# A change to a kernel

A Trainium2 kernel in raw Bass. Each change is traced through the code before it is run; then its result is given, and at the end why.

## The inputs

From the reference program:

~~~python
kernel_name = 'mk_prb_d1_jaxref_r8_b86ce2'
_drawn_inputs = setup_inputs
def setup_inputs(seed: int=0):
    np.random.seed(seed)
    _w = jnp.asarray
    def _L0_attn_setup():
        import jax, jax.numpy as jnp
        import numpy as np
        LN_EPS = 1e-05
        DENOM_EPS = 1e-06
        NUM_HEADS = 16
        def _layer_norm(x, gamma, beta):
            mu = jnp.mean(x, axis=-1, keepdims=True)
            var = jnp.mean(jnp.square(x - mu), axis=-1, keepdims=True)
            return (x - mu) * jax.lax.rsqrt(var + LN_EPS) * gamma + beta
        key = jax.random.key(seed)
        k1, k2, k3 = jax.random.split(key, 3)
        B, L, D = (4, 512, 128)
        x = jax.random.normal(k1, (B, L, D), dtype=jnp.float32)
        gamma = jnp.ones((D,), dtype=jnp.float32)
        beta = jnp.zeros((D,), dtype=jnp.float32)
        Wqkv = jax.random.normal(k2, (D, 3 * D), dtype=jnp.float32) / np.sqrt(D)
        Wout = jax.random.normal(k3, (D, D), dtype=jnp.float32) / np.sqrt(D)
        return {'x': x, 'gamma': gamma, 'beta': beta, 'Wqkv': Wqkv, 'Wout': Wout}
    _L0_attn_in = _L0_attn_setup()
    def _L0_ffn_setup():
        import jax, jax.numpy as jnp
        import numpy as np
        B, C, D = (2, 256, 128)
        I = 256
        E, K = (8, 2)
        CF = 1.25
        key = jax.random.key(seed)
        k1, k2, k3, k4 = jax.random.split(key, 4)
        scale = 0.02
        return {'hidden_states': jax.random.normal(k1, (B, C, D), jnp.float32), 'Wg': jax.random.normal(k2, (E, D), jnp.float32) * scale, 'W1': jax.random.normal(k3, (E, D, 2 * I), jnp.float32) * scale, 'W2': jax.random.normal(k4, (E, I, D), jnp.float32) * scale}
    _L0_ffn_in = _L0_ffn_setup()
    _d = {'L0_attn_x': _L0_attn_in['x'], 'L0_attn_gamma': _L0_attn_in['gamma'], 'L0_attn_beta': _L0_attn_in['beta'], 'L0_attn_Wqkv': _L0_attn_in['Wqkv'], 'L0_attn_Wout': _L0_attn_in['Wout'], 'L0_ffn_Wg': _L0_ffn_in['Wg'], 'L0_ffn_W1': _L0_ffn_in['W1'], 'L0_ffn_W2': _L0_ffn_in['W2']}
    _x0 = _d['L0_attn_x']
    _d['L0_attn_x'] = jax.random.normal(jax.random.fold_in(jax.random.key(seed), 1), (2, 1024, 128), dtype=_x0.dtype)
    del _x0
    return _d
def setup_inputs(seed=0):
    import zlib
    import numpy as np
    out = dict(_drawn_inputs(seed))
    spreads = {'L0_attn_gamma': (1.0, 0.6), 'L0_attn_beta': (0.0, 0.492)}
    factors = {'L0_ffn_Wg': 8.0, 'L0_ffn_W1': 8.0, 'L0_ffn_W2': 8.0}
    for name, (base, spread) in spreads.items():
        noise = np.random.default_rng([zlib.crc32(name.encode()), seed]).standard_normal(out[name].shape)
        drawn = base * np.exp(spread * noise) if base else spread * noise
        out[name] = jnp.asarray(drawn.astype(out[name].dtype))
    for name, factor in factors.items():
        out[name] = (out[name] * factor).astype(out[name].dtype)
    return out
~~~

## The kernel

This version passes the check below. Parts that the changes do not touch are left out, as marked.

~~~python
from contextlib import ExitStack
import concourse.bass as bass
from concourse import mybir
F32 = mybir.dt.float32
F32R = mybir.dt.float32r
F16 = mybir.dt.float16
BF16 = mybir.dt.bfloat16
I32 = mybir.dt.int32
ALU = mybir.AluOpType
ACT = mybir.ActivationFunctionType
AX = mybir.AxisListType
P = 128
LN_EPS = 1e-5
DENOM_EPS = 1e-6
HEADS = 16
TOP_K = 2
CAPACITY_FACTOR = 1.25
GROUP = 4
DENSE = 1
EARLY = 2
KV_LAG = 4
RESULTS_AT = 2
PIECE_SPOTS = 6
W1_IN_QKV = {1: 1, 3: 2, 5: 3}
W1_IN_STEP = {(0, 0): 4, (0, 1): 5, (1, 0): 6, (1, 1): 7}
LOW_IN_STEP = {(0, 0): 1, (0, 1): 2, (1, 0): 3, (1, 1): 4, (3, 1): 5, (5, 1): 6, (7, 1): 7}
DROPPED = 8192.0
PARTS = ((0, 3), (3, 2))
TOKEN, RANKS, GATES, ROW = 128, 129, 131, 136
def moe_attention_block(nc, x, gamma, beta, wqkv, wout, wg_t, w1, w2, out):
    B, L, D = x.shape
    N = B * L
    E, _, F2 = w1.shape
    F = F2 // 2
    T = N // P
    G = T // GROUP
    TB = L // P
    CAP = int(N * TOP_K * CAPACITY_FACTOR / E)
    ST = CAP // P
    R = E - DENSE
    RT = R * ST
    HD = D // HEADS
    FC = F // P
    QKV = 3 * D
    KVW = D + HEADS
    assert D == P and CAP % P == 0 and sum(n for _, n in PARTS) == ST and N <= 2048 and FC == 2
    assert TOKEN == D and DENSE == 1 and R % 2 == 1
    routed_steps = [(e, j0, nj) for e in range(DENSE, E) for j0, nj in PARTS]
    all_token_steps = [(e, g * GROUP, GROUP, None) for e in range(DENSE) for g in range(G)]
    steps = all_token_steps[EARLY:] + [(e, j0, nj, r) for r, (e, j0, nj) in enumerate(routed_steps)]
    S = len(steps)
    step_of_routed = [s for s in range(S) if steps[s][3] is not None]
    U = T // 2
    pieces = [[("queries", g)] for g in range(G)]
    for u in range(U + 2):
        pieces.append(([("transposes", u - 1)] if 0 <= u - 1 < U else [])
                      + ([("numerators", u)] if u < U else [])
                      + ([("projection", u - 2)] if u >= 2 else []))
    spots = [(s, c, i) for s in range(S) for c in range(FC) for i in range(2)]
    pieces_at = {}
    for i, piece in enumerate(pieces):
        pieces_at.setdefault(spots[i * PIECE_SPOTS // len(pieces)], []).extend(piece)
    sum_tiles, sums_with = [], {}
    def note_sum(name, tiles):
        sum_tiles.append(tiles)
        sums_with[name] = len(sum_tiles)
    for i in range(EARLY):
        for j in range(GROUP):
            note_sum(("early", i), (all_token_steps[i][1] + j,))
    for s in range(S):
        for c in range(FC):
            for i in range(2):
                for kind, u in pieces_at.get((s, c, i), []):
                    if kind == "projection":
                        note_sum((kind, u), (2 * u, 2 * u + 1))
        if s >= 1 and steps[s - 1][3] is None:
            for j in range(GROUP):
                note_sum(("step", s - 1), (steps[s - 1][1] + j,))
    for side in (1, 0):
        for g in range(G):
            note_sum(("routed", side, g), tuple(range(g * GROUP, (g + 1) * GROUP)))
    def earlier_sum(index, tiles):
        return max([i + 1 for i in range(index) if set(sum_tiles[i]) & set(tiles)], default=0)
    x_tiles = x.rearrange("b (t p) d -> p (b t) d", p=P)
    out_tiles = out.rearrange("b (t p) d -> p (b t) d", p=P)
    x_slots = nc.dram_tensor("x_slots", [R * CAP, ROW], F32).ap()
    x_slots_tiles = x_slots.rearrange("(r j p) w -> p r j w", p=P, j=ST)
    y_sums = [nc.dram_tensor(f"y_sums{i}", [N + CAP, D], F32).ap() for i in range(2)]
    y_sums_tiles = [y.rearrange("(t p) d -> p t d", p=P) for y in y_sums]
    with ExitStack() as ctx:
        def sb(name, shape, dt=F32):
            return ctx.enter_context(nc.sbuf_tensor(name, shape, dt))
        def sem(name):
            return ctx.enter_context(nc.semaphore(name))
        xs = sb("xs", [P, T, D])
        acc = xs
        xa = sb("xa", [P, T, ROW])
        xn = xa[:, :, 0:D]
        xT_hi = sb("xT_hi", [P, N], F32R)
        xT_lo = sb("xT_lo", [P, N], F32R)
        w1_raw = sb("w1_raw", [P, E, F2])
        w1_hi = sb("w1_hi", [P, E, F2], F32R)
        w1_lo = sb("w1_lo", [P, E, F2], F32R)
        w2_sb = sb("w2_sb", [P, E, FC, D])
        wqkv_sb = sb("wqkv_sb", [P, QKV])
        wqkv_hi = sb("wqkv_hi", [P, QKV], F32R)
        wqkv_lo = sb("wqkv_lo", [P, QKV], F32R)
        wout_sb = sb("wout_sb", [P, D])
        wg_sb = sb("wg_sb", [P, E])
        gamma_sb = sb("gamma_sb", [P, 1])
        beta_sb = sb("beta_sb", [P, 1])
        bias = sb("bias", [P, QKV])
        ident = sb("ident", [P, P])
        earlier = sb("earlier", [P, P], BF16)
        ones_bf = sb("ones_bf", [P, P], BF16)
        head_block = sb("head_block", [P, D])
        head_cols = sb("head_cols", [P, HEADS])
        first_slot = sb("first_slot", [P, T, E])
        rank = sb("rank", [P, T, E])
        vacant = sb("vacant", [P, ST, ROW])
        zeros = sb("zeros", [P, D])
        eps = sb("eps", [P, 1])
        minus_one = sb("minus_one", [P, 1])
        unused = sb("unused", [P, 1])
        stats = sb("stats", [P, T, 6])
        mv = sb("mv", [P, T, 2])
        std1 = sb("std1", [P, T])
        inv1 = sb("inv1", [P, T])
        nmi = sb("nmi", [P, T])
        var2 = sb("var2", [P, T])
        std2 = sb("std2", [P, T])
        inv2 = sb("inv2", [P, T])
        rest = sb("rest", [P, T, E])
        eq = sb("eq", [P, T, E])
        chosen = sb("chosen", [P, TOP_K, T, E])
        top = [sb(f"top{k}", [P, T]) for k in range(TOP_K)]
        gap = sb("gap", [P, T])
        gap_exp = sb("gap_exp", [P, T])
        gate_sum = sb("gate_sum", [P, T])
        gate0 = sb("gate0", [P, T])
        assigned = sb("assigned", [P, T, E], BF16)
        kept = sb("kept", [P, T])
        slot_all = sb("slot_all", [P, T, E])
        drop = sb("drop", [P, T, E])
        picked = sb("picked", [P, TOP_K, T, E])
        slot = sb("slot", [P, TOP_K, T])
        slot_i = sb("slot_i", [P, TOP_K, T], I32)
        gate_dense = sb("gate_dense", [P, T])
        gate_part = sb("gate_part", [P, T])
        gate_pair = sb("gate_pair", [P, RT, TOP_K])
        gate_slot = sb("gate_slot", [P, RT])
        rows = sb("rows", [P, RT, ROW])
        xg_hi = [sb(f"xg_hi{i}", [P, 3 * P], F32R) for i in range(2)]
        xg_lo = [sb(f"xg_lo{i}", [P, 3 * P], F32R) for i in range(2)]
        y_early = sb("y_early", [P, EARLY, GROUP * P])
        gelu = [sb(f"gelu{i}", [P, GROUP * P]) for i in range(2)]
        hid = [sb(f"hid{i}", [P, FC, GROUP * P]) for i in range(2)]
        pre = sb("pre", [P, T, 2 * D])
        wqkv_g, beta_cols = (pre[:, 0:2, :].rearrange("p t n -> p (t n)")[:, a:b] for a, b in ((0, QKV), (QKV, QKV + P)))
        xT = pre[:, T // 2:T, :].rearrange("p t n -> p (t n)")
        val = sb("val", [P, T, D + 2])
        expo = sb("expo", [P, T, 2 * D])
        qT = sb("qT", [P, N])
        state = [sb(f"state{b}", [P, KVW]) for b in range(B)]
        den = sb("den", [P, 2, HEADS])
        den_inv = sb("den_inv", [P, 2, HEADS])
        att = [sb(f"att{i}", [P, 2, D]) for i in range(2)]
        v_bias = [att[b][:, 0, :] for b in range(B)]
        attT = [sb(f"attT{i}", [P, 2 * P]) for i in range(2)]
        fetched = expo[:, :, :].rearrange("p (k h) c -> p k (h c)", k=2).rearrange("p k (t d) -> p k t d", d=D)
        bank_x = [ctx.enter_context(nc.psum_tensor(f"bank_x{i}", [P, 512], F32)) for i in range(2)]
        bank_h = [ctx.enter_context(nc.psum_tensor(f"bank_h{i}", [P, 512], F32)) for i in range(4)]
        bank_y = ctx.enter_context(nc.psum_tensor("bank_y", [P, 512], F32))
        bank_a = ctx.enter_context(nc.psum_tensor("bank_a", [P, 512], F32))
        x_in = [sem(f"x_in{g}") for g in range(G)]
        small_in = sem("small_in")
        w1_in = [sem(f"w1_in{i}") for i in range(E // 2)]
        w2_in = [sem(f"w2_in{i}") for i in range(2)]
        vacant_stored = sem("vacant_stored")
        zeros_stored = sem("zeros_stored")
        rows_out = sem("rows_out")
        rows_in = [sem(f"rows_in{e}") for e in range(R)]
        y_added = [sem(f"y_added{i}") for i in range(2)]
        fetched_in = [[sem(f"fetched_in{i}_{g}") for g in range(G)] for i in range(2)]
        out_stored = sem("out_stored")
        ident_ready = sem("ident_ready")
        vacant_ready = sem("vacant_ready")
        zeros_ready = sem("zeros_ready")
        const_ready = sem("const_ready")
        pool_step = sem("pool_step")
        dve_step = sem("dve_step")
        eps_ready = sem("eps_ready")
        mv_ready = sem("mv_ready")
        std1_ready = sem("std1_ready")
        nmi_ready = sem("nmi_ready")
        xn_ready = sem("xn_ready")
        xn_act_ready = sem("xn_act_ready")
        xT_raw = sem("xT_raw")
        xT_hi_ready = sem("xT_hi_ready")
        xT_first_ready = sem("xT_first_ready")
        xT_late_ready = sem("xT_late_ready")
        xT_ready = sem("xT_ready")
        wsmall_ready = sem("wsmall_ready")
        logits_ready = sem("logits_ready")
        acc_ready = sem("acc_ready")
        w1_hi_ready = sem("w1_hi_ready")
        w1_first_ready = sem("w1_first_ready")
        w1_lo_ready = sem("w1_lo_ready")
        gap_ready = sem("gap_ready")
        gap_exp_ready = sem("gap_exp_ready")
        assigned_ready = sem("assigned_ready")
        before_ready = sem("before_ready")
        slots_ready = sem("slots_ready")
        inv2_ready = sem("inv2_ready")
        bias_raw = sem("bias_raw")
# ... lines 216 to 240 left out
        gate_ready = sem("gate_ready")
        up_done = sem("up_done")
        gelu_ready = sem("gelu_ready")
        hid_ready = sem("hid_ready")
        down_done = sem("down_done")
        y_evac = sem("y_evac")
        acc_added = sem("acc_added")
        block = ctx.enter_context(nc.Block())
        @block.sync
        def _(sp):
            for g in range(G):
                sp.dma_start(xs[:, g * GROUP:(g + 1) * GROUP, :],
                             x_tiles[:, g * GROUP:(g + 1) * GROUP, :]).then_inc(x_in[g], 16)
            def load_w1(i):
                sp.dma_start(w1_raw[:, 2 * i:2 * i + 2, :],
                             w1[2 * i:2 * i + 2].rearrange("e p n -> p e n")).then_inc(w1_in[i], 16)
            load_w1(0)
            sp.dma_start(w2_sb[:, 0:2, :, :],
                         w2[0:2].rearrange("e (c p) d -> p e c d", p=P)).then_inc(w2_in[0], 16)
            sp.wait_ge(vacant_ready, 1)
            for r in range(R):
                sp.dma_start(x_slots_tiles[:, r, :, :], vacant[:, :, :]).then_inc(vacant_stored, 16)
            for i in range(1, E // 2):
                load_w1(i)
            sp.dma_start(w2_sb[:, 2:E, :, :],
                         w2[2:E].rearrange("e (c p) d -> p e c d", p=P)).then_inc(w2_in[1], 16)
            sp.wait_ge(zeros_ready, 1)
            for i in range(2):
                sp.dma_start(y_sums_tiles[i][:, :, :],
                             zeros[:, :].unsqueeze(1).broadcast_to((P, T + ST, D))).then_inc(zeros_stored, 16)
            sp.wait_ge(rows_out, 16 * TOP_K * T)
            for r in range(R):
                sp.dma_start(rows[:, r * ST:(r + 1) * ST, :], x_slots_tiles[:, r, :, :]).then_inc(rows_in[r], 16)
            for i in (1, 0):
                sp.wait_ge(y_added[i], 16 * ST * len(range(i, R, 2)))
                for g in range(G):
                    sp.dma_start(fetched[:, i, g * GROUP:(g + 1) * GROUP, :],
                                 y_sums_tiles[i][:, g * GROUP:(g + 1) * GROUP, :]).then_inc(fetched_in[i][g], 16)
            for g in range(G):
                sp.wait_ge(acc_added, sums_with["routed", 0, g])
                sp.dma_start(out_tiles[:, g * GROUP:(g + 1) * GROUP, :],
                             acc[:, g * GROUP:(g + 1) * GROUP, :]).then_inc(out_stored, 16)
            sp.wait_ge(out_stored, 16 * G)
        @block.gpsimd
        def _(pool):
            count = [0]
            def link(ins):
                count[0] += 1
                ins.then_inc(pool_step, 1)
                pool.wait_ge(pool_step, count[0])
            link(nc.gpsimd.memset(ident[:], 0.0))
            nc.gpsimd.affine_select(out=ident[:], in_=ident[:], compare_op=ALU.not_equal, fill=1.0,
                                    base=0, pattern=[[-1, P]], channel_multiplier=1).then_inc(ident_ready, 1)
            link(nc.gpsimd.memset(vacant[:], 0.0))
            nc.gpsimd.iota(vacant[:, :, TOKEN:TOKEN + 1].bitcast(I32), pattern=[[P, ST], [0, 1]], base=N,
                           channel_multiplier=1).then_inc(vacant_ready, 1)
            link(nc.gpsimd.memset(xa[:, :, D:ROW], 0.0))
            nc.gpsimd.iota(xa[:, :, TOKEN:TOKEN + 1].bitcast(I32), pattern=[[P, T], [0, 1]], base=0,
                           channel_multiplier=1)
            nc.gpsimd.memset(zeros[:], 0.0).then_inc(zeros_ready, 1)
            link(nc.gpsimd.memset(earlier[:], 1.0))
            nc.gpsimd.affine_select(out=earlier[:], in_=earlier[:], compare_op=ALU.is_gt, fill=0.0,
                                    base=0, pattern=[[1, P]], channel_multiplier=-1)
            nc.gpsimd.memset(ones_bf[:], 1.0)
            nc.gpsimd.iota(rank[:], pattern=[[0, T], [-1, E]], base=E, channel_multiplier=0,
                           allow_small_or_imprecise_dtypes=True)
            link(nc.gpsimd.memset(first_slot[:], DROPPED))
            nc.gpsimd.iota(first_slot[:, :, DENSE:E], pattern=[[0, T], [CAP, R]], base=0,
                           channel_multiplier=0, allow_small_or_imprecise_dtypes=True).then_inc(const_ready, 1)
            link(nc.gpsimd.memset(head_cols[:], 1.0))
            link(nc.gpsimd.affine_select(out=head_cols[:], in_=head_cols[:], compare_op=ALU.is_ge, fill=0.0,
                                         base=0, pattern=[[-HD, HEADS]], channel_multiplier=1))
            link(nc.gpsimd.affine_select(out=head_cols[:], in_=head_cols[:], compare_op=ALU.is_ge, fill=0.0,
                                         base=HD - 1, pattern=[[HD, HEADS]], channel_multiplier=-1))
            nc.gpsimd.tensor_copy(head_block[:, :].rearrange("p (h c) -> p h c", h=HEADS),
                                  head_cols[:, :].unsqueeze(2).broadcast_to((P, HEADS, HD))).then_inc(const_ready, 1)
            pool.wait_ge(w1_hi_ready, 1)
            nc.gpsimd.tensor_tensor(w1_lo[:, 0, :], w1_raw[:, 0, :], w1_hi[:, 0, :].bitcast(F32),
                                    ALU.subtract).then_inc(w1_first_ready, 1)
            pool.wait_ge(xT_hi_ready, 1)
            nc.gpsimd.tensor_tensor(xT_lo[:, 0:512], xT[:, 0:512], xT_hi[:, 0:512].bitcast(F32),
                                    ALU.subtract).then_inc(xT_first_ready, 1)
            pool.wait_ge(vacant_stored, 16 * R)
            pool.wait_ge(xn_act_ready, G)
            for k in range(TOP_K):
                pool.wait_ge(slots_ready, k + 1)
                for t in range(T):
                    nc.gpsimd.indirect_dma_start(
                        x_slots, bass.IndirectOffsetOnAxis(ap=slot_i[:, k, t:t + 1], axis=0), xa[:, t, :], None,
                        bounds_check=R * CAP - 1, oob_is_err=False,
                    ).then_inc(rows_out, 16)
            pool.wait_ge(zeros_stored, 16 * 2)
            for r in range(R):
                if r >= 2:
                    pool.wait_ge(y_added[r % 2], 16 * ST * (r // 2))
                for i, (j0, nj) in enumerate(PARTS):
                    pool.wait_ge(y_evac, len(PARTS) * r + i + 1)
                    for n in range(r * ST + j0, r * ST + j0 + nj):
                        nc.gpsimd.indirect_dma_start(
                            y_sums[r % 2],
                            bass.IndirectOffsetOnAxis(ap=rows[:, n, TOKEN:TOKEN + 1].bitcast(I32), axis=0),
                            rows[:, n, 0:D], None, compute_op=ALU.add,
                        ).then_inc(y_added[r % 2], 16)
        @block.scalar
        def _(act):
            act.dma_start(wqkv_sb[:, :], wqkv).then_inc(small_in, 16)
            act.dma_start(wg_sb[:, :], wg_t).then_inc(small_in, 16)
            act.dma_start(gamma_sb[:, :], gamma).then_inc(small_in, 16)
            act.dma_start(beta_sb[:, :], beta).then_inc(small_in, 16)
            act.dma_start(wout_sb[:, :], wout).then_inc(small_in, 16)
            def root(g):
                act.wait_ge(mv_ready, g + 1)
                nc.scalar.activation(std1[:, g * GROUP:(g + 1) * GROUP], mv[:, g * GROUP:(g + 1) * GROUP, 1],
                                     ACT.Sqrt, bias=eps[:, 0:1]).then_inc(std1_ready, 1)
            def normalise(g):
                act.wait_ge(nmi_ready, g + 1)
                for t in range(g * GROUP + 2, (g + 1) * GROUP):
                    ins = nc.scalar.activation(xn[:, t, :], xs[:, t, :], ACT.Identity, scale=inv1[:, t:t + 1],
                                               bias=nmi[:, t:t + 1])
                ins.then_inc(xn_act_ready, 1)
            def transposed(g):
                act.wait_ge(xT_raw, g + 1)
                nc.scalar.activation(xT[:, g * 512:(g + 1) * 512], bank_x[g % 2][:, :],
                                     ACT.Copy).then_inc(xT_ready, 1)
            def upper_transposed(g):
                act.wait_ge(xT_ready, g + 1)
                nc.scalar.activation(xT_hi[:, g * 512:(g + 1) * 512], xT[:, g * 512:(g + 1) * 512],
                                     ACT.Copy).then_inc(xT_hi_ready, 1)
            def upper_w1(e):
                act.wait_ge(w1_in[e // 2], 16)
                nc.scalar.activation(w1_hi[:, e, :], w1_raw[:, e, :], ACT.Copy).then_inc(w1_hi_ready, 1)
            act.wait_ge(eps_ready, 1)
            nc.scalar.activation(unused[:, :], eps[:, :], ACT.Sqrt)
            root(0)
            root(1)
            normalise(0)
            root(2)
            normalise(1)
            transposed(0)
            root(3)
            normalise(2)
            transposed(1)
            normalise(3)
            transposed(2)
            upper_w1(0)
            act.wait_ge(var2_ready, 1)
            nc.scalar.activation(std2[:, :], var2[:, :], ACT.Sqrt, bias=eps[:, 0:1]).then_inc(std2_ready, 1)
            upper_transposed(0)
            transposed(3)
            nc.scalar.activation(unused[:, :], eps[:, :], ACT.Exp)
            for g in range(1, G):
                upper_transposed(g)
            act.wait_ge(bias_raw, 1)
            nc.scalar.activation(bias[:, 0:2 * D], bank_a[:, 0:2 * D], ACT.Copy, bias=1.0)
            nc.scalar.activation(bias[:, 2 * D:QKV], bank_a[:, 2 * D:QKV], ACT.Copy).then_inc(bias_ready, 1)
            act.wait_ge(gap_ready, 1)
# ... lines 397 to 405 left out
            def scaled_values(t):
                nc.scalar.activation(val[:, t, 0:D], bank_h[t % 4][:, 2 * D:QKV], ACT.Copy,
                                     scale=inv2[:, t:t + 1]).then_inc(val_ready, 1)
            def early_evacuate(i):
                act.wait_ge(early_down, i + 1)
                nc.scalar.activation(y_early[:, i, :], bank_x[i][:, :], ACT.Copy).then_inc(early_y, 1)
# ... lines 412 to 422 left out
            def attention_piece(kind, u):
                if kind == "queries":
                    act.wait_ge(qT_raw, u + 1)
                    nc.scalar.activation(qT[:, u * 512:(u + 1) * 512], bank_x[1][:, :],
                                         ACT.Copy).then_inc(qT_ready, 1)
                elif kind == "transposes":
                    act.wait_ge(attT_raw, u + 1)
                    if u >= 2:
                        act.wait_ge(proj_raw, u - 1)
                    nc.scalar.activation(attT[u % 2][:, :], bank_x[1][:, 0:2 * P],
                                         ACT.Copy).then_inc(attT_ready, 1)
            def split_rows(s):
                r = steps[s][3]
                cols = steps[s][2] * P
                act.wait_ge(xg_raw, r + 1)
                if r >= 2:
                    act.wait_ge(up_done, FC * (step_of_routed[r - 2] + 1))
                nc.scalar.activation(xg_hi[r % 2][:, 0:cols], bank_x[0][:, 0:cols],
                                     ACT.Copy).then_inc(xg_hi_ready, 1)
            def evacuate(s):
                e, j0, nj, r = steps[s]
                if r is None:
                    return
                act.wait_ge(gate_ready, e - DENSE + 1)
                act.wait_ge(down_done, s + 1)
                for j in range(nj):
                    n = (e - DENSE) * ST + j0 + j
                    ins = nc.scalar.activation(rows[:, n, 0:D], bank_y[:, j * D:(j + 1) * D], ACT.Copy,
                                               scale=gate_slot[:, n:n + 1])
                ins.then_inc(y_evac, 1)
            act.wait_ge(early_hid, FC * EARLY)
            nc.scalar.activation(unused[:, :], eps[:, :], ACT.Gelu)
            for s in range(S):
                cols = steps[s][2] * P
                for c in range(FC):
# ... lines 458 to 467 left out
                    for piece in pieces_at.get((s, c, 1), []):
                        attention_piece(*piece)
                    if c == 0 and s + 1 < S and steps[s + 1][3] is not None:
                        split_rows(s + 1)
                if s >= 1:
# ... lines 473 to 475 left out
        def _(dve):
            count = [0]
            def link(ins):
                count[0] += 1
                ins.then_inc(dve_step, 1)
                dve.wait_ge(dve_step, count[0])
# ... lines 482 to 484 left out
            def statistics(g):
                dve.wait_ge(x_in[g], 16)
                for t in range(g * GROUP, (g + 1) * GROUP):
                    ins = nc.vector.bn_stats(stats[:, t, :], xs[:, t, :])
                link(ins)
                for t in range(g * GROUP, (g + 1) * GROUP):
                    ins = nc.vector.bn_aggr(mv[:, t, :], stats[:, t, :])
                ins.then_inc(mv_ready, 1)
            def normalise(g):
                t0, t1 = g * GROUP, (g + 1) * GROUP
                dve.wait_ge(std1_ready, g + 1)
                link(nc.vector.reciprocal(inv1[:, t0:t1], std1[:, t0:t1]))
                nc.vector.scalar_tensor_tensor(nmi[:, t0:t1], mv[:, t0:t1, 0], -1.0, inv1[:, t0:t1],
                                               ALU.mult, ALU.mult).then_inc(nmi_ready, 1)
                for t in range(t0, t0 + 2):
                    ins = nc.vector.tensor_scalar(xn[:, t, :], xs[:, t, :], mv[:, t, 0:1], inv1[:, t:t + 1],
                                                  ALU.subtract, ALU.mult)
                ins.then_inc(xn_ready, 1)
            statistics(0)
            statistics(1)
            normalise(0)
            statistics(2)
            normalise(1)
            dve.wait_ge(small_in, 16 * 5)
            nc.vector.tensor_copy(beta_cols, beta_sb[:, 0:1].broadcast_to((P, P))).then_inc(wsmall_ready, 1)
            statistics(3)
            normalise(2)
            normalise(3)
            link(nc.vector.tensor_tensor(var2[:, :], mv[:, :, 1], inv1[:, :], ALU.mult))
            nc.vector.tensor_tensor(var2[:, :], var2[:, :], inv1[:, :], ALU.mult).then_inc(var2_ready, 1)
            def first_sum(g):
                dve.wait_ge(xn_ready, g + 1)
                dve.wait_ge(xn_act_ready, g + 1)
                nc.vector.tensor_tensor(acc[:, g * GROUP:(g + 1) * GROUP, :], xs[:, g * GROUP:(g + 1) * GROUP, :],
                                        xn[:, g * GROUP:(g + 1) * GROUP, :], ALU.add).then_inc(acc_ready, 1)
            for g in range(G - 1):
                first_sum(g)
            dve.wait_ge(std2_ready, 1)
            nc.vector.reciprocal(inv2[:, :], std2[:, :]).then_inc(inv2_ready, 1)
            link(nc.vector.tensor_scalar(wqkv_g, wqkv_sb[:, :], gamma_sb[:, 0:1], None, ALU.mult))
            link(nc.vector.tensor_copy(wqkv_hi[:, :], wqkv_g))
            nc.vector.tensor_tensor(wqkv_lo[:, :], wqkv_g, wqkv_hi[:, :].bitcast(F32),
                                    ALU.subtract).then_inc(wsmall_ready, 1)
            first_sum(G - 1)
            def over_experts(ap):
                return ap.unsqueeze(2).broadcast_to((P, T, E))
            dve.wait_ge(const_ready, 1)
            dve.wait_ge(logits_ready, 1)
            scores = logits = bank_y[:, 0:T * E].rearrange("p (t e) -> p t e", e=E)
            for k in range(TOP_K):
                first = xa[:, :, RANKS + k]
                link(nc.vector.tensor_reduce(top[k][:, :], scores, AX.X, ALU.max))
                if k == 1:
                    nc.vector.tensor_tensor(gap[:, :], top[1][:, :], top[0][:, :], ALU.subtract).then_inc(gap_ready, 1)
                link(nc.vector.tensor_tensor(eq[:, :, :], scores, over_experts(top[k][:, :]), ALU.is_equal))
                link(nc.vector.tensor_tensor(eq[:, :, :], eq[:, :, :], rank[:, :, :], ALU.mult))
                link(nc.vector.tensor_reduce(first, eq[:, :, :], AX.X, ALU.max))
                link(nc.vector.tensor_tensor(chosen[:, k, :, :], eq[:, :, :], over_experts(first), ALU.is_equal))
                if k == 0:
                    link(nc.vector.scalar_tensor_tensor(rest[:, :, :], chosen[:, 0, :, :], -3e38, logits,
                                                        ALU.mult, ALU.add))
                    scores = rest[:, :, :]
            nc.vector.tensor_tensor(assigned[:, :, :], chosen[:, 0, :, :], chosen[:, 1, :, :],
                                    ALU.add).then_inc(assigned_ready, 1)
            dve.wait_ge(gap_exp_ready, 1)
            link(nc.vector.tensor_scalar(gate_sum[:, :], gap_exp[:, :], 1.0, None, ALU.add))
            link(nc.vector.reciprocal(gate0[:, :], gate_sum[:, :]))
            nc.vector.tensor_copy(xa[:, :, GATES], gate0[:, :])
            nc.vector.tensor_tensor(xa[:, :, GATES + 1], gate0[:, :], gap_exp[:, :], ALU.mult)
            dve.wait_ge(before_ready, 1)
            before = bank_y[:, 128:128 + T * E].rearrange("p (t e) -> p t e", e=E)
            nc.vector.tensor_scalar(drop[:, :, :], before, float(CAP), DROPPED, ALU.is_ge, ALU.mult)
            link(nc.vector.tensor_tensor(slot_all[:, :, :], before, first_slot[:, :, :], ALU.add))
            link(nc.vector.tensor_tensor(slot_all[:, :, :], slot_all[:, :, :], drop[:, :, :], ALU.add))
            for k in range(TOP_K):
                link(nc.vector.tensor_tensor(picked[:, k, :, :], chosen[:, k, :, :], slot_all[:, :, :], ALU.mult))
                link(nc.vector.tensor_reduce(slot[:, k, :], picked[:, k, :, :], AX.X, ALU.add))
                nc.vector.tensor_copy(slot_i[:, k, :], slot[:, k, :]).then_inc(slots_ready, 1)
            nc.vector.tensor_scalar(kept[:, :], before[:, :, 0], float(CAP), None, ALU.is_lt).then_inc(slots_ready, 1)
            def lower_transposed(g):
                dve.wait_ge(xT_hi_ready, g + 1)
                nc.vector.tensor_tensor(xT_lo[:, g * 512:(g + 1) * 512], xT[:, g * 512:(g + 1) * 512],
                                        xT_hi[:, g * 512:(g + 1) * 512].bitcast(F32),
                                        ALU.subtract).then_inc(xT_late_ready, 1)
            def lower_w1(e):
                dve.wait_ge(w1_hi_ready, e + 1)
                nc.vector.tensor_tensor(w1_lo[:, e, :], w1_raw[:, e, :], w1_hi[:, e, :].bitcast(F32),
                                        ALU.subtract).then_inc(w1_lo_ready, 1)
            def early_hidden(i):
                for c in range(FC):
                    dve.wait_ge(early_gelu, FC * i + c + 1)
                    nc.vector.tensor_tensor(hid[i % 2][:, c, :], gelu[c][:, :], bank_h[2 * c + 1][:, :],
                                            ALU.mult).then_inc(early_hid, 1)
            lower_transposed(1)
            early_hidden(0)
            lower_transposed(2)
            lower_transposed(3)
            link(nc.vector.tensor_tensor(gate_dense[:, :], chosen[:, 0, :, 0], xa[:, :, GATES], ALU.mult))
            link(nc.vector.tensor_tensor(gate_part[:, :], chosen[:, 1, :, 0], xa[:, :, GATES + 1], ALU.mult))
            link(nc.vector.tensor_tensor(gate_dense[:, :], gate_dense[:, :], gate_part[:, :], ALU.add))
            link(nc.vector.tensor_tensor(gate_dense[:, :], gate_dense[:, :], kept[:, :], ALU.mult))
            early_hidden(1)
            def queries_keys(t):
                dve.wait_ge(qkv_raw, t + 1)
                nc.vector.scalar_tensor_tensor(pre[:, t, :], bank_h[t % 4][:, 0:2 * D], inv2[:, t:t + 1],
                                               bias[:, 0:2 * D], ALU.mult, ALU.add).then_inc(pre_ready, 1)
            def elu(u):
                dve.wait_ge(exp_ready, u + 1)
                nc.vector.scalar_tensor_tensor(pre[:, 2 * u:2 * u + 2, :], expo[:, 2 * u:2 * u + 2, :], 1.0,
                                               pre[:, 2 * u:2 * u + 2, :], ALU.min, ALU.max).then_inc(qk_ready, 1)
            dve.wait_ge(bias_ready, 1)
            for u in range(U):
                queries_keys(2 * u)
                queries_keys(2 * u + 1)
                if u >= 1:
                    elu(u - 1)
            elu(U - 1)
            sums = [0]
            def before_sum(tiles):
                if sums[0] == 0:
                    dve.wait_ge(acc_ready, G)
                elif earlier_sum(sums[0], tiles):
                    dve.wait_ge(acc_added, earlier_sum(sums[0], tiles))
                sums[0] += 1
            def add_fetched(side, g):
                group = slice(g * GROUP, (g + 1) * GROUP)
                dve.wait_ge(fetched_in[side][g], 16)
                before_sum(tuple(range(g * GROUP, (g + 1) * GROUP)))
                nc.vector.tensor_tensor(acc[:, group, :], acc[:, group, :], fetched[:, side, group, :],
                                        ALU.add).then_inc(acc_added, 1)
            def attention_piece(kind, u):
                if kind == "numerators":
                    dve.wait_ge(att_raw, u + 1)
                    both = bank_a[:, 0:2 * KVW].rearrange("p (t c) -> p t c", t=2)
                    link(nc.vector.tensor_scalar(den[:, :, :], both[:, :, D:KVW], DENOM_EPS, None, ALU.add))
                    link(nc.vector.reciprocal(den_inv[:, :, :], den[:, :, :]))
                    if u >= 2:
                        dve.wait_ge(attT_raw, u - 1)
                    nc.vector.tensor_tensor(
                        att[u % 2][:, :, :].rearrange("p t (h c) -> p t h c", h=HEADS),
                        both[:, :, 0:D].rearrange("p t (h c) -> p t h c", h=HEADS),
                        den_inv[:, :, :].unsqueeze(3).broadcast_to((P, 2, HEADS, HD)), ALU.mult).then_inc(att_ready, 1)
                elif kind == "projection":
                    dve.wait_ge(proj_raw, u + 1)
# ... lines 629 to 632 left out
            def add_early(i):
                _, t0, nt, _ = all_token_steps[i]
                dve.wait_ge(early_y, i + 1)
                for j in range(nt):
                    before_sum((t0 + j,))
                    nc.vector.scalar_tensor_tensor(
                        acc[:, t0 + j, :], y_early[:, i, j * D:(j + 1) * D], gate_dense[:, t0 + j:t0 + j + 1],
                        acc[:, t0 + j, :], ALU.mult, ALU.add).then_inc(acc_added, 1)
            def states():
                dve.wait_ge(const_ready, 2)
                dve.wait_ge(kv_added, B)
                for b in range(B):
                    kv = bank_y[:, b * (D + 2):(b + 1) * (D + 2)]
                    link(nc.vector.tensor_scalar(v_bias[b], bias[:, 2 * D:QKV], kv[:, D:D + 1], None, ALU.mult))
                    link(nc.vector.tensor_tensor(v_bias[b], v_bias[b], kv[:, 0:D], ALU.add))
                    nc.vector.tensor_tensor(state[b][:, 0:D], v_bias[b], head_block[:, :], ALU.mult)
                    nc.vector.tensor_scalar(state[b][:, D:KVW], head_cols[:, :], kv[:, D:D + 1], None,
                                            ALU.mult).then_inc(state_ready, 1)
            def split_rows(s):
                r = steps[s][3]
                cols = steps[s][2] * P
                dve.wait_ge(xg_hi_ready, r + 1)
                nc.vector.tensor_tensor(xg_lo[r % 2][:, 0:cols], bank_x[0][:, 0:cols],
                                        xg_hi[r % 2][:, 0:cols].bitcast(F32),
                                        ALU.subtract).then_inc(xg_lo_ready, 1)
            def slot_gates(e):
                first = (e - DENSE) * ST
                dve.wait_ge(rows_in[e - DENSE], 16)
                link(nc.vector.scalar_tensor_tensor(
                    gate_pair[:, first:first + ST, :], rows[:, first:first + ST, RANKS:RANKS + TOP_K], float(E - e),
                    rows[:, first:first + ST, GATES:GATES + TOP_K], ALU.is_equal, ALU.mult))
                nc.vector.tensor_reduce(gate_slot[:, first:first + ST], gate_pair[:, first:first + ST, :],
                                        AX.X, ALU.add).then_inc(gate_ready, 1)
            def add_dense(s):
                _, t0, nt, r = steps[s]
                if r is not None:
                    return
                dve.wait_ge(down_done, s + 1)
                for j in range(nt):
                    before_sum((t0 + j,))
                    nc.vector.scalar_tensor_tensor(
                        acc[:, t0 + j, :], bank_y[:, j * D:(j + 1) * D], gate_dense[:, t0 + j:t0 + j + 1],
                        acc[:, t0 + j, :], ALU.mult, ALU.add).then_inc(acc_added, 1)
# ... lines 676 to 678 left out
            for s in range(S):
                cols = steps[s][2] * P
                for c in range(FC):
# ... lines 682 to 691 left out
                    for piece in pieces_at.get((s, c, 1), []):
                        attention_piece(*piece)
                    if c == 0 and s + 1 < S and steps[s + 1][3] is not None:
                        split_rows(s + 1)
                        if steps[s + 1][1] == 0:
# ... lines 697 to 703 left out
        def _(pe):
            def product(dst, halves):
                (a_hi, a_lo), (b_hi, b_lo) = halves
                nc.tensor.matmul(dst, a_lo, b_hi, start=True, stop=False)
                nc.tensor.matmul(dst, a_hi, b_lo, start=False, stop=False)
                return nc.tensor.matmul(dst, a_hi, b_hi, start=False, stop=True)
            def x_halves(t):
                return xT_hi[:, t * P:(t + 1) * P], xT_lo[:, t * P:(t + 1) * P]
            def transpose_group(g):
                pe.wait_ge(xn_ready, g + 1)
                pe.wait_ge(xn_act_ready, g + 1)
                if g >= 2:
                    pe.wait_ge(xT_ready, g - 1)
                for j in range(GROUP):
                    ins = nc.tensor.transpose(bank_x[g % 2][:, j * P:(j + 1) * P], xn[:, g * GROUP + j, :],
                                              ident[:, :])
                ins.then_inc(xT_raw, 1)
            def logits_group(g):
                pe.wait_ge(xT_ready, g + 1)
                for t in range(g * GROUP, (g + 1) * GROUP):
                    ins = nc.tensor.matmul(bank_y[:, t * E:(t + 1) * E], xT[:, t * P:(t + 1) * P], wg_sb[:, :],
                                           start=True, stop=True)
                if g == G - 1:
                    ins.then_inc(logits_ready, 1)
# ... lines 728 to 737 left out
            nc.tensor.matmul(bank_a[:, 0:QKV], beta_cols, wqkv_sb[:, :],
                             start=True, stop=True).then_inc(bias_raw, 1)
            def wait_halves(g):
                if g == 0:
                    pe.wait_ge(xT_first_ready, 1)
                else:
                    pe.wait_ge(xT_late_ready, g)
            def qkv_tile(t):
                wait_halves(t // GROUP)
                if t >= 4:
                    pe.wait_ge(val_ready, t - 3)
                product(bank_h[t % 4][:, 0:QKV], (x_halves(t), (wqkv_hi[:, :], wqkv_lo[:, :]))).then_inc(qkv_raw, 1)
# ... lines 750 to 762 left out
            def early_results(i):
                e = all_token_steps[i][0]
                pe.wait_ge(early_hid, FC * (i + 1))
                pe.wait_ge(w2_in[min(e // 2, 1)], 16)
                for j in range(GROUP):
                    for c in range(FC):
                        ins = nc.tensor.matmul(bank_x[i][:, j * D:(j + 1) * D], hid[i][:, c, j * P:(j + 1) * P],
                                               w2_sb[:, e, c, :], start=(c == 0), stop=(c == FC - 1))
                ins.then_inc(early_down, 1)
# ... lines 772 to 774 left out
            before = bank_y[:, 128:128 + T * E]
            nc.tensor.matmul(before, earlier[:, :], assigned[:, :, :], start=True, stop=False)
            for t in range(T - 1):
                ins = nc.tensor.matmul(before[:, (t + 1) * E:].rearrange("p (t e) -> p t e", e=E), ones_bf[:, :],
                                       assigned[:, t:t + 1, :].broadcast_to((P, T - 1 - t, E)),
                                       start=False, stop=(t == T - 2))
            ins.then_inc(before_ready, 1)
            early_products(1)
# ... lines 783 to 787 left out
            def kv_tile(t):
                b = t // TB
                if t == 0:
                    pe.wait_ge(slots_ready, TOP_K + 1)
                pe.wait_ge(qk_ready, t // 2 + 1)
                pe.wait_ge(val_ready, t + 1)
                ins = nc.tensor.matmul(bank_y[:, b * (D + 2):(b + 1) * (D + 2)], pre[:, t, D:2 * D], val[:, t, :],
                                       start=(t % TB == 0), stop=(t % TB == TB - 1))
                if t % TB == TB - 1:
                    ins.then_inc(kv_added, 1)
# ... lines 798 to 806 left out
            def attention_piece(kind, u):
# ... lines 808 to 816 left out
                elif kind == "numerators":
# ... lines 818 to 823 left out
                    for i in range(2):
                        t = 2 * u + i
                        ins = nc.tensor.matmul(bank_a[:, i * KVW:(i + 1) * KVW], qT[:, t * P:(t + 1) * P],
                                               state[t // TB][:, :], start=True, stop=True)
                    ins.then_inc(att_raw, 1)
                elif kind == "transposes":
# ... lines 830 to 837 left out
                else:
# ... lines 839 to 841 left out
                    for i in range(2):
                        ins = nc.tensor.matmul(bank_x[0][:, i * D:(i + 1) * D], attT[u % 2][:, i * P:(i + 1) * P],
                                               wout_sb[:, :], start=True, stop=True)
                    ins.then_inc(proj_raw, 1)
            def transpose_slots(s):
                e, j0, nj, r = steps[s]
                if j0 == 0:
                    pe.wait_ge(rows_in[e - DENSE], 16)
                pe.wait_ge(*bank_x0_read[0])
                bank_x0_read[0] = (xg_lo_ready, r + 1)
                for j in range(nj):
                    n = (e - DENSE) * ST + j0 + j
                    ins = nc.tensor.transpose(bank_x[0][:, j * P:(j + 1) * P], rows[:, n, 0:D], ident[:, :])
                ins.then_inc(xg_raw, 1)
            def up(s):
                e, j0, nj, r = steps[s]
                cols = nj * P
                if r is None:
                    right = xT_hi[:, j0 * P:j0 * P + cols], xT_lo[:, j0 * P:j0 * P + cols]
                else:
# ... lines 862 to 865 left out
                for c in range(FC):
                    if c == 1 and s + 1 < S and steps[s + 1][3] is not None:
                        transpose_slots(s + 1)
                    if s >= 1:
# ... lines 870 to 878 left out
            def down(s):
                e, _, nj, _ = steps[s]
                pe.wait_ge(hid_ready, FC * (s + 1))
                if s >= 1:
                    if steps[s - 1][3] is not None:
                        pe.wait_ge(y_evac, steps[s - 1][3] + 1)
                    else:
                        pe.wait_ge(acc_added, sums_with["step", s - 1])
                else:
                    pe.wait_ge(state_ready, B)
                pe.wait_ge(w2_in[min(e // 2, 1)], 16)
                for j in range(nj):
                    for c in range(FC):
# ... lines 892 to 900 left out
def kernel(L0_attn_x, L0_attn_gamma, L0_attn_beta, L0_attn_Wqkv, L0_attn_Wout, L0_ffn_Wg, L0_ffn_W1, L0_ffn_W2):
# ... lines 902 to 913 left out
    }
    nc = bacc.Bacc("TRN2", target_bir_lowering=False, num_devices=1)
    arrays, args = {}, []
    for name, a in laid_out.items():
        a = np.ascontiguousarray(a)
        arrays[f"in_{name}"] = a
        args.append(nc.dram_tensor(f"in_{name}", a.shape, mybir.dt.from_np(a.dtype), kind="ExternalInput").ap())
    shape = np.asarray(L0_attn_x).shape
    args.append(nc.dram_tensor("out_block", shape, F32, kind="ExternalOutput").ap())
# ... lines 923 to 926 left out
~~~

## The check

Each version is built for the chip and then run in the instruction-level simulator with its race detector on. The run must end, and the outputs must be finite and agree with the reference within bounds. A version can fail by a data race, a semaphore race, a deadlock, NaN or inf, wrong values, a read of memory that it has not written, or a refusal by the build. The simulator fills memory that was never written with NaN and refuses most reads of bytes that still belong to an earlier tile.

## Change 1, to the kernel above

~~~diff
--- before.py
+++ after.py
@@ -83,8 +83,8 @@
         return max([i + 1 for i in range(index) if set(sum_tiles[i]) & set(tiles)], default=0)
     x_tiles = x.rearrange("b (t p) d -> p (b t) d", p=P)
     out_tiles = out.rearrange("b (t p) d -> p (b t) d", p=P)
-    x_slots = nc.dram_tensor("x_slots", [R * CAP, ROW], F32).ap()
-    x_slots_tiles = x_slots.rearrange("(r j p) w -> p r j w", p=P, j=ST)
+    x_slots = nc.dram_tensor("x_slots", [R * CAP + TOP_K * N, ROW], F32).ap()
+    x_slots_tiles = x_slots[0:R * CAP, :].rearrange("(r j p) w -> p r j w", p=P, j=ST)
     y_sums = [nc.dram_tensor(f"y_sums{i}", [N + CAP, D], F32).ap() for i in range(2)]
     y_sums_tiles = [y.rearrange("(t p) d -> p t d", p=P) for y in y_sums]
     with ExitStack() as ctx:
@@ -145,6 +145,7 @@
         picked = sb("picked", [P, TOP_K, T, E])
         slot = sb("slot", [P, TOP_K, T])
         slot_i = sb("slot_i", [P, TOP_K, T], I32)
+        no_slot = sb("no_slot", [P, TOP_K, T])
         gate_dense = sb("gate_dense", [P, T])
         gate_part = sb("gate_part", [P, T])
         gate_pair = sb("gate_pair", [P, RT, TOP_K])
@@ -304,6 +305,8 @@
             nc.gpsimd.memset(ones_bf[:], 1.0)
             nc.gpsimd.iota(rank[:], pattern=[[0, T], [-1, E]], base=E, channel_multiplier=0,
                            allow_small_or_imprecise_dtypes=True)
+            nc.gpsimd.iota(no_slot[:], pattern=[[N, TOP_K], [P, T]], base=R * CAP, channel_multiplier=1,
+                           allow_small_or_imprecise_dtypes=True)
             link(nc.gpsimd.memset(first_slot[:], DROPPED))
             nc.gpsimd.iota(first_slot[:, :, DENSE:E], pattern=[[0, T], [CAP, R]], base=0,
                            channel_multiplier=0, allow_small_or_imprecise_dtypes=True).then_inc(const_ready, 1)
@@ -327,7 +330,6 @@
                 for t in range(T):
                     nc.gpsimd.indirect_dma_start(
                         x_slots, bass.IndirectOffsetOnAxis(ap=slot_i[:, k, t:t + 1], axis=0), xa[:, t, :], None,
-                        bounds_check=R * CAP - 1, oob_is_err=False,
                     ).then_inc(rows_out, 16)
             pool.wait_ge(zeros_stored, 16 * 2)
             for r in range(R):
@@ -559,7 +561,7 @@
             for k in range(TOP_K):
                 link(nc.vector.tensor_tensor(picked[:, k, :, :], chosen[:, k, :, :], slot_all[:, :, :], ALU.mult))
                 link(nc.vector.tensor_reduce(slot[:, k, :], picked[:, k, :, :], AX.X, ALU.add))
-                nc.vector.tensor_copy(slot_i[:, k, :], slot[:, k, :]).then_inc(slots_ready, 1)
+                nc.vector.tensor_tensor(slot_i[:, k, :], slot[:, k, :], no_slot[:, k, :], ALU.min).then_inc(slots_ready, 1)
             nc.vector.tensor_scalar(kept[:, :], before[:, :, 0], float(CAP), None, ALU.is_lt).then_inc(slots_ready, 1)
             def lower_transposed(g):
                 dve.wait_ge(xT_hi_ready, g + 1)
~~~

### Trace

1. Hunk by hunk.
   - DRAM `x_slots` grows by `TOP_K * N` rows, and `x_slots_tiles` views only rows `0:R*CAP`.
   - New SBUF tile `no_slot`, [P, 2, 16] F32.
   - New Pool `iota` fills it before the linked `memset(first_slot)`.
   - The scatter loses `bounds_check` and `oob_is_err`.
   - DVE writes `slot_i` by `tensor_tensor(... ALU.min)` in place of `tensor_copy`; the `slots_ready` increment moves along with it.

2. Sizes: B=2, L=1024, N=2048, T=16, E=8, CAP=2048·2·1.25/8=640, ST=5, R=7. R·CAP=4480, and `x_slots` now has 8576 rows. The slice is 7·5·128=4480 rows, so the rearrange gives r=7. The seven `vacant` stores cover exactly rows 0..4479. Are rows 4480..8575 ever read unwritten? The only reader is the `rows` load through `x_slots_tiles[:, r, :, :]`, which stops at 4479.

3. Values of `no_slot[p,k,t]` are 4480 + 2048k + 128t + p. First: 4480. Middle (k=0, t=15, p=127): 6527. Next (k=1, t=0, p=0): 6528. Last: 4480+2048+1920+127=8575, the last row. All 4096 are distinct, and F32 holds them exactly.

4. Values of `slot`. A kept routed pair has (e-1)·640+before with before<640, at most 4479, so `min` returns it. A dropped routed pair adds 8192 to at least 640, giving at least 8832; `min` returns `no_slot`. An expert 0 pair has 8192+before, before dropping adds another 8192. For k=0, `no_slot` is at most 6527, so it wins.

5. Can expert 0 at k=1 lose uniqueness? For token n, `no_slot`=6528+n, which exceeds 8192+before only when before < n-1664. At n=1664 that needs a negative count. At n=2047 it needs before<383, where an even load gives about 512. It would take a shortfall of roughly a quarter in expert 0's load over nearly the whole sequence. Were it met, the index would be 8192+before<8575: in bounds, and in a row nobody reads. Values cannot change, but two unordered DMAs could then name one scrap row. The router rows share one scale and the input is normalised, so such a shortfall looks unlikely; the printed lines do not exclude it.

6. Without the bounds check, can an index leave the tensor? Every index is at most `no_slot`, hence at most 8575, and at least 0. The `y_sums` scatter already uses the call without these two arguments, so the form is accepted.

7. Is `no_slot` complete before DVE reads it? DVE executes `dve.wait_ge(const_ready, 1)` before the top-k loop. The first `const_ready` increment sits on the `first_slot` iota, after the new iota. The Trainium skill (GPSIMD Engine Reference) says each core starts its next instruction after finishing its share, and completion needs all eight cores. The linked memset in between also completes after every core has passed the new iota. The second increment, on `head_block`, comes later still, so value 1 has one source.

8. Pool neighbours: `rank` iota before, `memset(first_slot)` after. Neither touches `no_slot`, and `pool_step` counts do not change because the new iota is not linked. Three-dimensional output with two pattern pairs matches the form used for `rank`.

9. The DVE operation: two F32 SBUF inputs starting at partition 0 and an I32 SBUF output. Both start in the same quadrant, which clears the warning about two SBUF inputs. VectorE computes in fp32, exact below 2^24, and the inputs are whole numbers at most in the tens of thousands. `slot` was written by the linked `tensor_reduce`, so the read is ordered. The output dtype conversion is the one `tensor_copy` made.

10. Scatter synchronisation: Pool waits `vacant_stored` 16·7=112, `xn_act_ready` 4 and `slots_ready` k+1. The increment still follows the `slot_i` write. `rows_out` still receives 16·32=512 increments, matching `16 * TOP_K * T`. More bytes are now really written, but into rows apart from the vacant fill and the loads. `xa` is only read, and its rank and gate columns are written earlier on DVE.

11. Space: the printed SBUF tiles add to about 206,040 bytes per partition; `no_slot` adds 128, giving 206,168 against about 212,800 usable. About 6.6 KB remains, and DRAM growth is 4096·136·4, about 2.2 MB.

12. Do results downstream change? Kept slots receive the same rows, vacant ones keep token N+i and zero gates. Expert 0 is served by `gate_dense`, which does not read `slot_i`. So outputs should be unchanged.

13. Weighing: the riskiest new access is the scatter without `bounds_check` into rows 4480..8575, closed by the `ALU.min` against `no_slot`, whose maximum is 8575. The residual risk is a scrap-row collision at k=1 under a strongly underloaded expert 0. The forecast is a pass.

Verdict before the run: it passes the check (chance of passing: 91 in 100).

### Result

The version passed the check.

## Why change 1 passed

A near version failed with a data race:

~~~text
RaceCondition: Single-core race (core 0)
WRITE(x_slots) without proper synchronization with prior op WRITE(x_slots) that updates rows_out to 16, but this WRITE only waited on rows_out >= 0. Both are SDMA packets (numbered per (queue, engine) ring, over the whole run, in the order their producers registered them): prior is packet #0 on SWDGE queue 0 (qPoolDynamic) engine 1; current is packet #1 on SWDGE queue 0 (qPoolDynamic) engine 1: same ring (engine 1), but no packet from #0 up to (not including) #1 carries DMB or WB, and a bit on the later packet itself orders nothing before it. Remedy: DMB or WB on the earlier packet (or one bet [cut]
[cut]
~~~

From that version to this one:

~~~diff
--- before.py
+++ after.py
@@ -84,5 +84,5 @@
     x_tiles = x.rearrange("b (t p) d -> p (b t) d", p=P)
     out_tiles = out.rearrange("b (t p) d -> p (b t) d", p=P)
-    x_slots = nc.dram_tensor("x_slots", [R * CAP + P, ROW], F32).ap()
+    x_slots = nc.dram_tensor("x_slots", [R * CAP + TOP_K * N, ROW], F32).ap()
     x_slots_tiles = x_slots[0:R * CAP, :].rearrange("(r j p) w -> p r j w", p=P, j=ST)
     y_sums = [nc.dram_tensor(f"y_sums{i}", [N + CAP, D], F32).ap() for i in range(2)]
@@ -146,5 +146,5 @@
         slot = sb("slot", [P, TOP_K, T])
         slot_i = sb("slot_i", [P, TOP_K, T], I32)
-        no_slot = sb("no_slot", [P, 1])
+        no_slot = sb("no_slot", [P, TOP_K, T])
         gate_dense = sb("gate_dense", [P, T])
         gate_part = sb("gate_part", [P, T])
@@ -306,5 +306,5 @@
             nc.gpsimd.iota(rank[:], pattern=[[0, T], [-1, E]], base=E, channel_multiplier=0,
                            allow_small_or_imprecise_dtypes=True)
-            nc.gpsimd.iota(no_slot[:], pattern=[[0, 1]], base=R * CAP, channel_multiplier=1,
+            nc.gpsimd.iota(no_slot[:], pattern=[[N, TOP_K], [P, T]], base=R * CAP, channel_multiplier=1,
                            allow_small_or_imprecise_dtypes=True)
             link(nc.gpsimd.memset(first_slot[:], DROPPED))
@@ -562,6 +562,5 @@
                 link(nc.vector.tensor_tensor(picked[:, k, :, :], chosen[:, k, :, :], slot_all[:, :, :], ALU.mult))
                 link(nc.vector.tensor_reduce(slot[:, k, :], picked[:, k, :, :], AX.X, ALU.add))
-                nc.vector.tensor_scalar(slot_i[:, k, :], slot[:, k, :], no_slot[:, 0:1], None,
-                                        ALU.min).then_inc(slots_ready, 1)
+                nc.vector.tensor_tensor(slot_i[:, k, :], slot[:, k, :], no_slot[:, k, :], ALU.min).then_inc(slots_ready, 1)
             nc.vector.tensor_scalar(kept[:, :], before[:, :, 0], float(CAP), None, ALU.is_lt).then_inc(slots_ready, 1)
             def lower_transposed(g):
~~~

Removing the bounds check makes every pair without a routed slot really write a row of `x_slots`. The 32 scatters follow each other with no wait on `rows_out` between them, so two that name one row are unordered writes.

The near version had `no_slot` as `[P, 1]` with `pattern=[[0, 1]]`. Every slotless pair of partition p went to row 4480 + p, in all 16 columns and both k. Its message reports two writes of `x_slots`: the prior one takes `rows_out` to 16, the later one waited only for `rows_out >= 0`. These are likely the scatters of k = 0, t = 0 and t = 1. The message supplies the rule: two writes by packets on the same ring are not ordered without a barrier or a wait. The skill's DMA page agrees.

Here `pattern=[[N, TOP_K], [P, T]]` with `channel_multiplier=1` gives 4480 + 2048k + 128t + p, 4096 distinct rows ending at 8575 in a tensor of 8576. `ALU.min` with `no_slot[:, k, :]` leaves kept slots, at most 4479, alone. Only expert 0 at k = 1 could fall below its own row, when its `before` count is under n - 1664. The rows added are outside `x_slots_tiles`, so nothing reads them.

On a chip. No chip run of this version is shown, and a pass in the simulator leaves that open.

The trace in hindsight. The forecast was right. Step 3 decided it, with step 4: distinct rows for pairs without a slot, kept slots untouched. The space total recounts to 206,168 bytes. Step 5 left open a collision at k = 1 and rested its likelihood on a guess about expert 0's load. The passing run reports no such collision for the checked inputs; a load that starves expert 0 was not run. Step 13 names the upper bound 8575 as the closing fact, which closes only the out-of-bounds risk; distinctness, which the near version's race turns on, was closed in step 3. The run also settles the call without `bounds_check`, and the `ALU.min` with an I32 output.

To carry over. When a bounds check that dropped indirect writes is replaced by scrap rows, check that the scrap index is distinct across all scatters in flight, not just across partitions, and that the clamp selects it for every dropped value.
